# A change to a kernel

A Trainium2 kernel in raw Bass. Each change is traced through the code before it is run; then its result is given, and at the end why.

## The inputs

From the reference program:

~~~python
kernel_name = 'mk_decoder_postln_d2_seqx_r8_8b4b5c'
~~~

The reference program's inputs, by name, type and shape:

~~~text
x: float32 [4, 256, 256]
ctx_2048: float32 [4, 64, 256]
L0_attn_w_attn: float32 [256, 768]
L0_attn_b_attn: float32 [768]
L0_attn_w_proj: float32 [256, 256]
L0_attn_b_proj: float32 [256]
L0_xattn_Wq: float32 [256, 256]
L0_xattn_bq: float32 [256]
L0_xattn_Wk: float32 [256, 256]
L0_xattn_bk: float32 [256]
L0_xattn_Wv: float32 [256, 256]
L0_xattn_bv: float32 [256]
L0_xattn_Wo: float32 [256, 256]
L0_xattn_bo: float32 [256]
L0_ffn_router_w: float32 [256, 64]
L0_ffn_router_bias: float32 [64]
L0_ffn_wg: float32 [64, 256, 64]
L0_ffn_wu: float32 [64, 256, 64]
L0_ffn_wd: float32 [64, 64, 256]
L0_ffn_swg: float32 [2, 256, 256]
L0_ffn_swu: float32 [2, 256, 256]
L0_ffn_swd: float32 [2, 256, 256]
L1_attn_w_qkv: float32 [256, 768]
L1_attn_w_out: float32 [256, 256]
L1_xattn_Wq: float32 [256, 256]
L1_xattn_bq: float32 [256]
L1_xattn_Wkv: float32 [256, 512]
L1_xattn_bkv: float32 [512]
L1_xattn_Wp: float32 [256, 256]
L1_xattn_bp: float32 [256]
L1_ffn_gate_w: float32 [256, 8]
L1_ffn_w0: float32 [8, 256, 512]
L1_ffn_w1: float32 [8, 256, 512]
L1_ffn_wo: float32 [8, 512, 256]
L1_ffn_decoder_segment_ids: int32 [4, 256]
L1_ffn_decoder_positions: int32 [4, 256]
~~~

## The kernel

This version passes the check below. Parts that the changes do not touch are left out, as marked.

~~~python
import concourse.bass as bass
from concourse import mybir
from contextlib import ExitStack
BATCH, SEQ, DIM = 4, 256, 256
CTX = 64
HEADS, HEAD_DIM = 16, 16
TILE = 128
TILES = BATCH * SEQ // TILE
CHUNKS = DIM // TILE
GROUPS = HEADS // 4
SCALE = HEAD_DIM ** -0.5
EPS = 1e-5
RSQRT_SEED = 1597463007.0
# ... lines 14 to 20 left out
        self.experts, self.picks, self.hidden, self.stage = experts, picks, hidden, stage
        self.tiles = BATCH * SEQ * picks // TILE + experts
        assert self.tiles % 4 == 0
        self.hT_banks, self.y_banks = ((6, 4), (7, 5)) if hidden < 128 else ((6, 6), (7, 7))
MOE0, MOE1 = Moe(64, 4, 64, 0), Moe(8, 2, 512, 1)
# ... lines 26 to 31 left out
def decoder_kernel(nc: bass.Bass, t: dict, out: bass.AP, stages: int = 99):
    f32, bf16, f16 = mybir.dt.float32, mybir.dt.bfloat16, mybir.dt.float16
    i32, u32 = mybir.dt.int32, mybir.dt.uint32
    ALU, ACT, AX = mybir.AluOpType, mybir.ActivationFunctionType, mybir.AxisListType
    with ExitStack() as ctx:
# ... lines 37 to 61 left out
        x_res = sb("x_res", [128, TILES, DIM])
# ... lines 63 to 75 left out
        y_acc = sb("y_acc", [128, TILES, DIM])
# ... lines 77 to 81 left out
        spacer = sb("spacer", [128, 1])
        stats = sb("stats", [128, TILES, 6])
        mean_var = sb("mean_var", [128, TILES, 2])
        rs_bits = sb("rs_bits", [128, TILES], i32)
        rs_y, rs_t, rs_v = sb("rs_y", [128, TILES]), sb("rs_t", [128, TILES]), sb("rs_v", [128, TILES])
# ... lines 87 to 183 left out
        const_loaded, const_ready, x_loaded, ctx_loaded, stored = map(
            sem, ("const_loaded", "const_ready", "x_loaded", "ctx_loaded", "stored"))
# ... lines 186 to 188 left out
        class Signals:
            by_dma = ("sent", "loaded", "stored", "fetched")
            def __init__(self, sems, before=None):
                self.sems = sems
                self.before = before or {n: 0 if n in self.by_dma else 1 for n in sems}
            def __getitem__(self, name):
                return self.sems[name]
            def __call__(self, name, n, buf=None):
                done = self.before[name]
                s = self.sems[name] if buf is None else self.sems[name][buf]
                return s, n + done if done else n
# ... lines 200 to 211 stand in the diff
        SELF1 = CROSS0.after(attention_counts(GROUPS, ("k_psum", "v_psum", "k_ready", "max_ready")))
        CROSS1 = SELF1.after(attention_counts(HEADS, ("shift_ready", "q_ready", "oT_psum")))
# ... lines 214 to 220 stand in the diff
        moe_sems["loaded"] = [sem(f"ffn_loaded{i}") for i in range(4)]
        moe_sems["stored"] = [sem(f"ffn_stored{i}") for i in range(4)]
# ... lines 223 to 234 stand in the diff
        router_w = [sb(f"router_w{m.stage}", [128, CHUNKS, m.experts]) for m in (MOE0, MOE1)]
        router_bias = sb("router_bias", [128, 64])
        QKV1 = Signals({n: sem(f"self1_{n}") for n in ("tok_ready", "qkv_ready", "vT_psum")})
        PARTS1 = Signals({n: sem(f"parts1_{n}") for n in ("psum", "ready")})
        kv1_sems = {n: sem(f"kv1_{n}") for n in ("k_psum", "v_psum", "k_ready", "vq_ready", "vT_psum",
                                                 "v_ready", "zeroed")}
        ctx_sems = {n: sem(f"ctx_{n}") for n in ("T_psum", "T_ready", "k_psum", "v_psum", "k_ready", "v_ready", "zeroed", "step")}
        zeroed, qbias1_ready = sem("zeroed"), sem("qbias1_ready")
        LAST = (None, SELF0, CROSS0, FFN0, SELF1, CROSS1, FFN1)[min(stages, 6)]
        block = ctx.enter_context(nc.Block())
        def batches(eng, before, heads, after):
            before(0)
            with eng.Fori(0, BATCH - 1) as b:
                heads(b, True)
                before(b + 1)
                after(b)
            heads(BATCH - 1, False)
            after(BATCH - 1)
        class Steps:
            def __init__(self, eng, s, turn, steps):
                self.eng, self.s, self.steps, self.n = eng, s, steps, 0
                self.base = turn * steps if steps else 0
            def __call__(self, ins):
                self.n += 1
                ins.then_inc(self.s, 1)
                self.eng.wait_ge(self.s, self.base + self.n)
            def done(self):
                assert self.n == self.steps, self.n
# ... lines 263 to 266 left out
        def _(sp):
            def tile_traffic(sp, moe, S):
                def load(j, u):
                    sp.dma_start(xg[u], sorted_x[moe.stage][bass.ds(j * TILE, TILE), :]).then_inc(S["loaded"][u], 16)
                def turn(j, u, load_next=True, store_last=True):
                    if load_next:
                        sp.wait_ge(*S("t_psum", j + 1))
                        load(j + 4, u)
                    if store_last:
                        v = (u + 1) % 4
                        sp.wait_ge(*S("y_copied", j - 2))
                        sp.dma_start(sorted_y[moe.stage][bass.ds((j - 3) * TILE, TILE), :], y_tile[v])\
                          .then_inc(S["stored"][v], 16)
                sp.wait_ge(*S("sent", 16 * TILES * moe.picks))
# ... lines 281 to 289 left out
            sp.dma_start(const[:], t["const"][:, 0:C_CAUSAL1]).then_inc(const_loaded, 16)
            sp.dma_start(causal_f, t["const"][:, C_CAUSAL1:C_COLS]).then_inc(const_loaded, 16)
            sp.dma_start(x_res[:], t["x"].rearrange("(i p) d -> p i d", p=128)).then_inc(x_loaded, 16)
            def attention_weights(lot):
                for n in W_ATTN:
                    if W_ATTN[n] == lot:
                        sp.dma_start(w_in[n], t[n].rearrange("(c p) n -> p c n", p=128)).then_inc(w_loaded[lot], 16)
                for n in BIAS_COL:
                    if BIAS_COL[n] == lot:
                        sp.dma_start(bias_col[n], t[n]).then_inc(w_loaded[lot], 16)
                for n in BIAS_ROW:
                    if BIAS_ROW[n] == lot:
                        sp.dma_start(bias_row[n], t[n].partition_broadcast(128)).then_inc(w_loaded[lot], 16)
            attention_weights(0)
            sp.dma_start(ctx_tok[:], t["ctx_2048"].rearrange("(i p) d -> p i d", p=128)).then_inc(ctx_loaded, 16)
            attention_weights(1)
            sp.dma_start(router_w[0][:], t["L0_ffn_router_w"].rearrange("(c p) n -> p c n", p=128)).then_inc(router_loaded[0], 16)
            sp.dma_start(router_bias[:], t["L0_ffn_router_bias"].partition_broadcast(128)).then_inc(router_loaded[0], 16)
            sp.dma_start(router_w[1][:], t["L1_ffn_gate_w"].rearrange("(c p) n -> p c n", p=128)).then_inc(router_loaded[1], 16)
            for w, n in ((shared_in[0], "L0_ffn_swg"), (shared_in[1], "L0_ffn_swu"), (shared_out, "L0_ffn_swd")):
                sp.dma_start(w, t[n].rearrange("(c p) n -> p c n", p=128)).then_inc(shared_loaded, 16)
            sp.wait_ge(zeroed, 2)
            for m in (MOE0, MOE1):
                z = sorted_x[m.stage].rearrange("(p r) d -> p r d", p=128)
                for r in range(0, m.tiles, 8):
                    sp.dma_start(z[:, r:r + 8, :], zeros[:].unsqueeze(1).to_broadcast([128, 8, DIM])).then_inc(zero_filled, 16)
# ... lines 316 to 321 left out
            if stages >= 3:
                if stages >= 4:
                    sp.wait_ge(*FFN0("sum_psum", BATCH))
# ... lines 325 to 327 left out
            if stages >= 4:
                sp.wait_ge(*FFN0("y_psum", MOE0.tiles))
                for q in range(4):
                    sp.dma_start(expert_in[:, q * 4096:(q + 1) * 4096], t["expert_in1"][:, q * 4096:(q + 1) * 4096])\
                      .then_inc(expert_loaded[1], 16)
                for q in range(2):
                    sp.dma_start(expert_out[:, q * 4096:(q + 1) * 4096], t["expert_out1"][:, q * 4096:(q + 1) * 4096])\
# ... lines 335 to 343 stand in the diff
            def transposes(dst, src):
                for kc in range(CHUNKS):
                    for i in range(2):
                        last = tr(dst[:, kc * 256 + i * 128:kc * 256 + (i + 1) * 128],
                                  src[:, i, kc * 128:(kc + 1) * 128], ident)
                return last
            def features_out(dst, w, c0, src):
# ... lines 351 to 371 left out
            def project_out(S, b, wo):
                pe.wait_ge(*S("o_ready", (b + 1) * GROUPS))
                transposes(bank[X_BANK], o_tok).then_inc(S["oT_psum"], 1)
                pe.wait_ge(*S("oT_ready", b + 1))
                tokens_out(bank[PROJ_BANK], oT, wo, 0).then_inc(S["proj_psum"], 1)
# ... lines 377 to 379 left out
            def before(b):
# ... lines 381 to 386 left out
            def heads(b, more):
                pe.wait_ge(*S("q_ready", b + 1))
                for i in range(HEADS + 5):
                    if i < HEADS:
                        rr, c, m = head_rows(i)
                        if i % 8 == 0:
                            pe.wait_ge(*S("km_ready", b * CHUNKS + i // 8 + 1))
# ... lines 394 to 400 left out
                    if 2 <= i < HEADS + 2:
# ... lines 402 to 405 left out
                        elif h == 0:
                            pe.wait_ge(*S("y_ready", b))
# ... lines 408 to 411 left out
                    if 3 <= i < HEADS + 3:
                        h = i - 3
                        if h == 0:
                            pe.wait_ge(*S("v_ready", b + 1))
# ... lines 416 to 429 left out
            pe.wait_ge(*SELF0("x_ready", 1))
# ... lines 431 to 440 left out
            pe.wait_ge(ctx_sems["v_ready"], 1)
            S = CROSS0
            def before(b):
                transpose_in(S, b)
                features_out(bank[Q_BANK], w_in["L0_xattn_Wq"], 0, xT).then_inc(S["q_psum"], 1)
            def heads(b, more):
                pe.wait_ge(*S("q_ready", b + 1))
                pe.wait_ge(*S("km_ready", (b + 1) * CHUNKS))
                for i in range(GROUPS + 4):
                    if i < GROUPS:
                        rr, c, _ = head_rows(4 * i)
# ... lines 452 to 457 left out
                    if 2 <= i < GROUPS + 2:
# ... lines 459 to 462 left out
                        elif g == 0:
                            pe.wait_ge(*S("y_ready", b))
# ... lines 465 to 469 left out
                    if 3 <= i < GROUPS + 3:
                        g = i - 3
                        if g == 0:
                            pe.wait_ge(*S("v_ready", b + 1))
# ... lines 474 to 484 left out
            def router(S, moe):
                def before(b):
# ... lines 487 to 497 left out
            def count_tokens(S, moe):
                E = moe.experts
                pe.wait_ge(*S("mask_ready", 1))
# ... lines 501 to 511 left out
            def expert_tiles(S, moe):
                H = moe.hidden
# ... lines 514 to 517 left out
                def experts(row, j, n):
                    src = tile_expert[0:1, row, bass.ds(j, n)]
                    _, v = nc.values_load_multi_w_load_instructions(
                        src, engines=PEe, min_val=0, max_val=(moe.experts - 1) >> row,
                        skip_runtime_bounds_check_because="routing clamps them to the experts there are")
                    return v
                def turn(j, u, e_gu, e_d, first=True, second=True, third=True, fourth=True):
# ... lines 525 to 529 left out
                    if second:
                        a = (u + 1) % 2
                        pe.wait_ge(*S("t_ready", j))
                        for n in range(1 if small else 2):
                            for kc in range(CHUNKS):
                                dst = bank[2 + a + 2 * n][:, 0:(2 * H if small else H)]
# ... lines 536 to 563 left out
                with pe.Fori(1, moe.tiles // 4) as q:
                    j = q * 4
                    _, e = nc.values_load_multi_w_load_instructions(
# ... lines 567 to 583 left out
            def before(b):
# ... lines 585 to 617 left out
            def full_heads(S, b, quantised):
                vv, pT = (v32_b, probsT_b) if quantised else (v32, probsT)
                for i in range(HEADS + 5):
# ... lines 621 to 658 left out
                    if 3 <= i < HEADS + 3:
                        h = i - 3
                        if h == 0 and not quantised:
                            pe.wait_ge(*S("v_ready", b + 1))
# ... lines 663 to 673 left out
            pe.wait_ge(*FFN0("x_ready", 1))
            S = SELF1
            def before(b):
                transpose_in(S, b)
                for n, bk, done in ((1, K_BANK, "k_psum"), (0, Q_BANK, "q_psum"), (2, V_BANK, "v_psum")):
                    if n == 2:
                        pe.wait_ge(*S("o_ready", b * GROUPS))
                    tokens_out(bank[bk], xT, w_in["L1_attn_w_qkv"], n * DIM).then_inc(S[done], 1)
# ... lines 682 to 684 left out
            def after(b):
                pe.wait_ge(*S("oT_ready", b + 1))
                tokens_out(bank[PROJ_BANK], oT, w_in["L1_attn_w_out"], 0).then_inc(S["proj_psum"], 1)
# ... lines 688 to 691 left out
            pe.wait_ge(*SELF1("x_ready", 1))
# ... lines 693 to 710 left out
            pe.wait_ge(kv1_sems["v_ready"], 1)
# ... lines 712 to 715 left out
            def before(b):
# ... lines 717 to 727 left out
            pe.wait_ge(*CROSS1("x_ready", 1))
# ... lines 729 to 734 left out
        def _(act):
            A = nc.scalar.activation
            def rows_in(S, b):
                act.wait_ge(*S("xT_psum", b))
                act.wait_ge(*S("xbo_ready", b))
                A(xb, x_res[:, bass.ds(b * 2, 2), :], ACT.Copy).then_inc(S["xb_ready"], 1)
# ... lines 741 to 749 left out
            def group_out(S, b, g, done):
                act.wait_ge(*S("pv_psum", done))
# ... lines 752 to 754 left out
            def outputs_T(S, b, bias):
                act.wait_ge(*S("oT_psum", b + 1))
                for c in range(CHUNKS):
                    last = A(oT[:, c, :], bank[X_BANK][:, c * 256:(c + 1) * 256], ACT.Identity, bias=bias[:, c:c + 1])
                last.then_inc(S["oT_ready"], 1)
# ... lines 760 to 763 left out
            def before(b):
# ... lines 765 to 770 left out
                last.then_inc(S["v_ready"], 1)
# ... lines 772 to 790 left out
            act.wait_ge(*SELF0("x_ready", 1))
# ... lines 792 to 805 left out
            last.then_inc(ctx_sems["v_ready"], 1)
            S = CROSS0
            def before(b):
                rows_T(S, b)
                query_out(S, b, qbias[1])
            def heads(b, more):
                for g in range(GROUPS + 3):
# ... lines 813 to 815 left out
                    if 2 <= g < GROUPS + 2:
                        act.wait_ge(*S("pT_psum", b * GROUPS + g - 1))
                        if g >= 4:
# ... lines 819 to 824 stand in the diff
            rows_in(S, 0)
            batches(act, before, heads, lambda b: outputs_T(S, b, bias_col["L0_xattn_bv"]))
            if stages == 2:
                return
            def route_exp(S, moe):
                act.wait_ge(*S("exp_in", 1))
                A(expw[:, :, 0:moe.experts], expw[:, :, 0:moe.experts], ACT.Exp).then_inc(S["exp_ready"], 1)
            def expert_tiles(S, moe):
                H = moe.hidden
                def turn(j, u, first=True, second=True, early=False):
# ... lines 835 to 840 left out
                    if second:
                        a = (u + 1) % 2
                        act.wait_ge(*S("gu_psum", j))
                        if not early:
                            act.wait_ge(*S("h_ready", j - 2))
                        A(silu_g[a][:, 0:H], bank[2 + a][:, 0:H], ACT.Silu).then_inc(S["act_ready"], 1)
                for j in range(4):
                    turn(j, j, second=j >= 1, early=j < 2)
                with act.Fori(1, moe.tiles // 4) as q:
# ... lines 850 to 856 stand in the diff
                def before(b):
                    act.wait_ge(*S("xT_psum", b + 1))
# ... lines 859 to 868 stand in the diff
            def before(b):
                act.wait_ge(*S("xT_s_psum", b + 1))
                act.wait_ge(*S("g_psum", b * 4))
                A(xT_s.rearrange("p c n -> p (c n)"), bank[SX_BANK][:], ACT.Copy).then_inc(S["xT_s_ready"], 1)
            def hidden(b, more):
                if more:
# ... lines 875 to 890 left out
            act.wait_ge(*FFN0("x_ready", 1))
            S = SELF1
            def before(b):
# ... lines 894 to 900 left out
            def heads(b, more):
                for h in range(HEADS + 3):
                    if h == 1:
# ... lines 904 to 908 left out
                        last.then_inc(S["v_ready"], 1)
                    if h < HEADS:
# ... lines 911 to 913 left out
                        for i in range(2):
                            last = A(probs[h % 3][:, i * SEQ:(i + 1) * SEQ], bank[S_BANKS[h % 3]][:, i * SEQ:(i + 1) * SEQ],
# ... lines 916 to 921 stand in the diff
            rows_in(S, 0)
            batches(act, before, heads, lambda b: None)
            if stages == 4:
                return
            act.wait_ge(*SELF1("x_ready", 1))
            def parts_out(dst, lot, first, last):
# ... lines 928 to 933 left out
            A(v32_b[:, :, :, 0:HEAD_DIM], bank[Q_BANK][:].rearrange("p (i h d) -> p i h d", i=2, h=HEADS), ACT.Copy)\
                .then_inc(kv1_sems["v_ready"], 1)
            parts_out(k_parts, 0, 0, 4)
            S = CROSS1
            def heads(b, more):
                parts_out(q_parts, b + 1, 0, 4)
                for h in range(HEADS + 3):
# ... lines 941 to 946 left out
                    if h < HEADS:
# ... lines 948 to 950 left out
                        for i in range(2):
                            last = A(probs[h % 3][:, i * SEQ:(i + 1) * SEQ], bank[S_BANKS[h % 3]][:, i * SEQ:(i + 1) * SEQ],
                                     ACT.Exp, bias=shift[:, h, i:i + 1], scale=q_scale[:, i, h:h + 1],
# ... lines 954 to 959 stand in the diff
            def after(b):
                act.wait_ge(*S("oT_psum", b + 1))
                for c in range(CHUNKS):
                    last = A(oT[:, c, :], bank[X_BANK][:, c * 256:(c + 1) * 256], ACT.Copy, scale=v_scale[:, c:c + 1])
                last.then_inc(S["oT_ready"], 1)
            rows_in(S, 0)
            batches(act, lambda b: rows_T(S, b), heads, after)
            if stages == 5:
# ... lines 968 to 974 stand in the diff
        def _(dve):
            V = nc.vector
            def normalise_group(S, b, g, step, summed=False):
# ... lines 978 to 982 left out
                else:
                    step(V.reciprocal(inv, o[:, :, :, HEAD_DIM]))
# ... lines 985 to 1021 stand in the diff
            V.tensor_copy(causal_b[:], const[:, C_CAUSAL:C_CAUSAL + 128]).then_inc(const_ready, 1)
            V.tensor_copy(tri_b[:], const[:, C_TRI:C_TRI + 128])
# ... lines 1024 to 1031 left out
            V.tensor_scalar(qbias[0][:], bias_col["L0_attn_b_attn"][:, 0:2], SCALE, None, ALU.mult).then_inc(const_ready, 1)
            S = SELF0
            def before(b):
                dve.wait_ge(*S("k_psum", b + 1))
                dve.wait_ge(*S("km_ready", b * CHUNKS))
                for c in range(CHUNKS):
                    last = V.tensor_scalar(kT[:, c, :], bank[K_BANK][:, c * 256:(c + 1) * 256],
                                           bias_col["L0_attn_b_attn"][:, 2 + c:3 + c], None, ALU.add)
# ... lines 1040 to 1046 stand in the diff
                        V.tensor_reduce(neg_max[:, h, 0:1], s[:, 0:128], AX.X, ALU.max, negate=True)
                        V.tensor_reduce(neg_max[:, h, 1:2], s[:, 128:384], AX.X, ALU.max, negate=True)\
                            .then_inc(S["max_ready"], 1)
# ... lines 1050 to 1052 left out
                            dve.wait_ge(*S("pv_psum", b * HEADS + h - 3))
                        V.tensor_copy(probsT[h % 2][:, 0:384], bank[PT_BANKS[h % 2]][:, 0:384]).then_inc(S["pT_ready"], 1)
                    if h >= 8 and h % 4 == 0:
# ... lines 1056 to 1063 stand in the diff
            V.tensor_scalar(qbias[1][:], bias_col["L0_xattn_bq"], SCALE, None, ALU.mult).then_inc(qbias1_ready, 1)
            V.memset(v32[:, 0], 0.0).then_inc(ctx_sems["zeroed"], 1)
# ... lines 1066 to 1070 left out
            dve.wait_ge(ctx_sems["v_ready"], 1)
            S = CROSS0
            def before(b):
                for a in range(2):
                    pp = slice(64 * a, 64 * a + 64)
                    last = V.tensor_copy(v32[pp, 0, a::2, 0:HEAD_DIM],
                                         cv[pp, bass.ds(b, 1), :].rearrange("p o (h a d) -> p (o h) a d", a=2, d=HEAD_DIM)[:, :, a, :])
# ... lines 1078 to 1084 stand in the diff
                            dve.wait_ge(*S("pT_psum", b * GROUPS + 1))
                        s = bank[S_BANKS[i % 3]][:].rearrange("p (i m k) -> p i m k", i=2, m=4)
                        m = neg_max[:, 4 * i:4 * i + 4, :].rearrange("p m i -> p i m")
                        step(V.tensor_reduce(m, s, AX.X, ALU.max, negate=True))
                        V.tensor_tensor(probs[i % 3][:].rearrange("p (i m k) -> p i m k", i=2, m=4), s,
                                        m.unsqueeze(3).to_broadcast([128, 2, 4, CTX]), ALU.add)\
                            .then_inc(S["shift_ready"], 1)
                    if i >= 4:
# ... lines 1093 to 1100 stand in the diff
                E, K = moe.experts, moe.picks
                TK = TILES * K
# ... lines 1103 to 1105 left out
                each_pick = lambda x: x.unsqueeze(2).to_broadcast([128, TILES, K, E])
                if moe is MOE0:
# ... lines 1108 to 1120 left out
                with nc.allow_low_precision("the mask is 0 or 1"):
                    V.tensor_reduce(mask_b[:, :, 0:E], oh.rearrange("p (i k) e -> p i e k", k=K), AX.X, ALU.add)\
                        .then_inc(S["mask_ready"], 1)
                beside(1)
                step(V.tensor_reduce(row_t[0], lg, AX.X, ALU.max))
                V.tensor_tensor(ew, lg, row_t[0].unsqueeze(2).to_broadcast([128, TILES, E]), ALU.subtract)\
                    .then_inc(S["exp_in"], 1)
                dve.wait_ge(*S("exp_ready", 1))
# ... lines 1129 to 1135 left out
                dve.wait_ge(*S("rank_psum", 1))
                cnt, tiles, upto, first, _ = [c[:, 0:E] for c in counts]
# ... lines 1138 to 1150 left out
                dve.sem_inc(S["placed"], 1)
# ... lines 1152 to 1154 left out
                V.tensor_scalar(e_diag, ident, e_col[1], None, ALU.mult).then_inc(S["e_ready"], 1)
                beside(3)
                dve.wait_ge(*S("e_psum", 1))
# ... lines 1158 to 1166 left out
                dve.sem_inc(S["routed"], 1)
            def expert_tiles(S, moe):
                H = moe.hidden
                small = moe is MOE0
                def turn(j, u, second=True, third=True, fourth=True, early=0, stored=None):
                    if second:
# ... lines 1173 to 1181 left out
                        else:
                            V.tensor_tensor(hid[a], silu_g[a], bank[4 + a][:], ALU.mult).then_inc(S["h_ready"], 1)
                    if third:
# ... lines 1185 to 1187 left out
                        if small:
                            V.tensor_scalar(hidT[u % 2][:, 0:128], bank[moe.hT_banks[u % 2]][:, 0:128], tile_half[:, bass.ds(j - 2, 1)],
                                            None, ALU.mult).then_inc(S["hT_ready"], 1)
                        else:
                            V.tensor_copy(hidT[u % 2], bank[moe.hT_banks[0]][:]).then_inc(S["hT_ready"], 1)
                    if fourth:
                        v = (u + 1) % 4
                        dve.wait_ge(*S("y_psum", j - 2))
                        if early == 0:
                            dve.wait_ge(*S("stored", (j - 3) // 4 * 16 if stored is None else stored, v))
# ... lines 1198 to 1205 left out
                for u in range(3):
                    turn(moe.tiles + u, u, second=u == 0, third=u <= 1)
            def combine(S, moe, step):
                for n in range(TILES * moe.picks):
                    i, k = n // moe.picks, n % moe.picks
                    dve.wait_ge(*S("fetched", 16 * (n // 8 + 1), n % 8))
                    ins = V.scalar_tensor_tensor(y_acc[:, i, :], y_pick[n % 8], pick_w[:, i, k:k + 1], y_acc[:, i, :],
# ... lines 1213 to 1221 stand in the diff
                    V.tensor_copy(logits[:, bass.ds(b * 2, 2), 0:moe.experts],
                                  bank[K_BANK][:, 0:128].rearrange("p (i e) -> p i e", i=2)[:, :, 0:moe.experts])\
                        .then_inc(S["logit_ready"], 1)
                dve.wait_ge(*S("logit_ready", BATCH))
            S = FFN0
            collect_logits(S, MOE0)
            dve.wait_ge(router_loaded[0], 32)
            step = Steps(dve, steps["ffn0"], 0, None)
# ... lines 1230 to 1242 left out
            route(S, MOE0, step, lambda n: parts[n]())
            summed(1)
            for b in (2, 3):
                hidden(b)
                summed(b)
# ... lines 1248 to 1254 stand in the diff
                for st in range(2):
                    last = V.transpose(dst[st].rearrange("p a j i -> p j a i"),
                                       src[:, st, :].rearrange("p (j d) -> p j d", d=HEAD_DIM).unsqueeze(2)
                                       .to_broadcast([128, HEADS, 2, HEAD_DIM]))
                return last
            def by_head(src, dst, step):
                step(blocks_T(src, dup))
                for st in range(2):
                    last = V.tensor_scalar(dst(st), dup[st][:, 0], parity[:, 0:1], None, ALU.mult)
                step(last)
# ... lines 1265 to 1272 stand in the diff
                                              AX.X, ALU.max, negate=True)
                        if quantised:
                            step(ins)
                            ins = V.tensor_tensor(shift[:, h, :], neg_max[:, h, :], q_scale[:, :, h], ALU.mult)
                        ins.then_inc(S["max_ready"], 1)
                    if 2 <= h < HEADS + 2:
                        if quantised:
                            dve.wait_ge(*S("shift_ready", b * HEADS + h - 1))
                        else:
                            dve.wait_ge(*S("pT_psum", b * HEADS + h - 1))
                        if h >= 4:
                            dve.wait_ge(*S("pv_psum", b * HEADS + h - 3))
                        if quantised:
                            with nc.allow_low_precision("whole numbers up to 255 are exact"):
                                V.tensor_scalar(probsT_b[h % 2], p_shifted[h % 2], ROUND, None, ALU.subtract)\
                                    .then_inc(S["pT_ready"], 1)
                        else:
                            V.tensor_copy(probsT[h % 2], bank[PT_BANKS[h % 2]][:]).then_inc(S["pT_ready"], 1)
                    if h >= 8 and h % 4 == 0:
                        normalise_group(S, b, h // 4 - 2, step, summed=quantised)
# ... lines 1293 to 1298 left out
            def before(b):
                step = Steps(dve, steps["self1_in"], b, 3)
                dve.wait_ge(*QKV1("tok_ready", b * 3 + 1))
                dve.wait_ge(*S("km_ready", b * CHUNKS))
# ... lines 1303 to 1305 left out
                for n, src, dst in ((1, q_tok, dup), (2, v_tok, dup_v)):
                    dve.wait_ge(*QKV1("tok_ready", b * 3 + n + 1))
                    step(blocks_T(src, dst))
                    dve.sem_inc(QKV1["qkv_ready"], 1)
# ... lines 1310 to 1316 stand in the diff
                by_head(o_tok, by_pos(oT), step)
# ... lines 1318 to 1325 stand in the diff
            step = Steps(dve, steps["kv1"], 0, None)
            V.memset(v32_b, 0.0).then_inc(kv1_sems["zeroed"], 1)
            heads_of = lambda x: x.rearrange("p i (h d) -> p i h d", h=HEADS)
            def quantise(x, s, step):
                step(V.tensor_reduce(s, heads_of(x), AX.X, ALU.max, apply_absolute_value=True))
                step(V.tensor_scalar(s, s, 1 / LEVELS, 1e-8, ALU.mult, ALU.max))
# ... lines 1332 to 1343 left out
            rows = k_int.rearrange("p i (h d) -> p (i h) d", h=HEADS)
# ... lines 1345 to 1368 left out
            def before(b):
                step = Steps(dve, steps["cross1_in"], b, 7)
# ... lines 1371 to 1376 left out
                with nc.allow_low_precision("whole numbers up to 127 are exact"):
                    step(V.tensor_scalar(expanded, q_int.rearrange("p i (h d) -> p (i h) d", h=HEADS).unsqueeze(2)
                                         .to_broadcast([128, 2 * HEADS, 4, HEAD_DIM]), ROUND - LEVELS, ROUND,
                                         ALU.max, ALU.subtract))
                dve.sem_inc(S["k_ready"], 1)
# ... lines 1382 to 1392 stand in the diff
            collect_logits(S, MOE1)
            V.tensor_copy(y_acc[:], x_res[:]).then_inc(S["y_init"], 1)
            step = Steps(dve, steps["ffn1"], 0, None)
            route(S, MOE1, step)
# ... lines 1397 to 1403 stand in the diff
            for signals in (SELF0, FFN0, QKV1, PARTS1):
                for n, s in signals.sems.items():
                    if n not in signals.by_dma:
                        pool.sem_inc(s, 1)
            def residual_rows(S, b, bias):
                pool.wait_ge(*S("xb_ready", b + 1))
                pool.wait_ge(*S("y_ready", b))
                P.tensor_tensor(xbo[:], xb[:], bias[:].unsqueeze(1).to_broadcast([128, 2, DIM]), ALU.add)\
                    .then_inc(S["xbo_ready"], 1)
            def masked_keys(S, b, src, n):
                for c in range(CHUNKS):
                    P.tensor_tensor(kTm[:, c, :, 0:n], src(c).to_broadcast([128, 4, n]),
                                    head_mask.unsqueeze(2).to_broadcast([128, 4, n]), ALU.mult)\
                        .then_inc(S["km_ready"], 1)
# ... lines 1418 to 1435 left out
            def send_rows(S, moe):
                pool.wait_ge(*S("placed", 1))
                pool.wait_ge(zero_filled, 16 * (MOE0.tiles + MOE1.tiles) // 8)
                for n in range(TILES * moe.picks):
                    P.indirect_dma_start(out=sorted_x[moe.stage],
                                         out_offset=bass.IndirectOffsetOnAxis(ap=pos[:, n:n + 1], axis=0),
                                         in_=x_res[:, n // moe.picks, :], in_offset=None).then_inc(S["sent"], 16)
            def fetch_outputs(S, moe):
                for v in range(4):
                    pool.wait_ge(*S("stored", 16 * moe.tiles // 4, v))
# ... lines 1446 to 1456 left out
            with pool.Fori(0, BATCH) as b:
                pool.wait_ge(*S("k_ready", b + 1))
                for st in range(2):
# ... lines 1460 to 1464 left out
                    last.then_inc(S["km_ready"], 1)
# ... lines 1466 to 1529 left out
~~~

## The check

Each version is built for the chip and then run in the instruction-level simulator with its race detector on. The run must end, and the outputs must be finite and agree with the reference within bounds. A version can fail by a data race, a semaphore race, a deadlock, NaN or inf, wrong values, a read of memory that it has not written, or a refusal by the build. The simulator fills memory that was never written with NaN and refuses most reads of bytes that still belong to an earlier tile. The race detector takes semaphore waits and drains, with what follows from them, as order. Queue order serves between TensorE's matmuls and transposes, except in the row-tile case below; on another engine it does not order a compute instruction's write after an earlier compute instruction's read, whatever the distance. It also counts as data races, when nothing orders them, two engines on one PSUM bank and 32-partition quadrant, reads included; two matmuls from different row tiles of one tiling mode into one bank and quadrant; and two Pool instructions in which different Q7 cores both read or both write the same 16 partitions, the cores being counted from each operand's start partition. A wait on an engine's compute instruction covers its earlier compute instructions. Most reads of SBUF or PSUM bytes last written under another tensor's name are refused, padding included.

## Change 1, to the kernel above

~~~diff
--- before.py
+++ after.py
@@ -200,12 +200,12 @@
             def after(self, counts):
                 return Signals(self.sems, {n: self.before[n] + counts.get(n, 0) for n in self.sems})
         once = ("xb_ready", "xbo_ready", "xT_psum", "xT_ready", "q_psum", "k_psum", "v_psum", "q_ready", "k_ready",
-                "v_ready", "oT_psum", "oT_ready", "proj_psum", "y_ready", "stats_ready")
+                "v_ready", "oT_psum", "oT_ready", "proj_psum", "y_ready")
         per_group = ("ot_ready", "back_psum", "o_ready")
         per_head = ("s_psum", "max_ready", "shift_ready", "p_ready", "pT_psum", "pT_ready", "pv_psum")
         def attention_counts(n, never):
             c = {**{k: BATCH for k in once}, **{k: BATCH * GROUPS for k in per_group}, **{k: BATCH * n for k in per_head},
-                 "km_ready": BATCH * CHUNKS, "x_ready": 1}
+                 "km_ready": BATCH * CHUNKS, "x_ready": 2}
             return {k: v for k, v in c.items() if k not in never}
         SELF0 = Signals({n: sem(f"att_{n}") for n in once + per_group + per_head + ("km_ready", "x_ready")})
         CROSS0 = SELF0.after(attention_counts(HEADS, ("shift_ready",)))
@@ -214,7 +214,7 @@
         per_batch = ("xb_ready", "xT_psum", "xT_ready", "logit_psum", "logit_ready")
         shared_batch = ("xb_s_ready", "xT_s_psum", "xT_s_ready", "y_init", "sum_psum")
         shared = ("g_psum", "silu_ready", "hid_ready")
-        single = ("mask_ready", "exp_in", "exp_ready", "rank_psum", "e_ready", "e_psum", "routed", "x_ready", "stats_ready", "placed")
+        single = ("mask_ready", "exp_in", "exp_ready", "rank_psum", "e_ready", "e_psum", "routed", "x_ready", "placed")
         per_tile = ("t_psum", "t_ready", "gu_psum", "act_ready", "h_ready", "hT_psum", "hT_ready", "y_psum", "y_copied")
         rows0 = TILES * MOE0.picks
         moe_sems = {n: sem(f"ffn_{n}") for n in per_batch + shared_batch + shared + single + per_tile + ("sent", "summed")}
@@ -223,12 +223,12 @@
         moe_sems["fetched"] = [sem(f"ffn_fetched{i}") for i in range(8)]
         FFN0 = Signals(moe_sems)
         FFN1 = FFN0.after({**{n: BATCH for n in per_batch + shared_batch}, **{n: BATCH * SHARED_HIDDEN // 128 for n in shared},
-                           **{n: 1 for n in single}, **{n: MOE0.tiles for n in per_tile},
+                           **{n: 1 for n in single}, "x_ready": 2, **{n: MOE0.tiles for n in per_tile},
                            "sent": 16 * rows0, "summed": rows0, "loaded": 16 * MOE0.tiles // 4,
                            "stored": 16 * MOE0.tiles // 4, "fetched": 16 * rows0 // 8})
         steps = {n: sem(f"{n}_step") for n in (
-            "self0_norm", "cross0_heads", "cross0_norm", "ffn0", "self1_out", "self1_in", "self1_norm", "kv1",
-            "cross1_heads", "cross1_in", "cross1_norm", "ffn1")}
+            "self0_norm", "cross0_heads", "ffn0", "self1_out", "self1_in", "self1_norm", "kv1",
+            "cross1_heads", "cross1_in", "ffn1", "ln", "early_ln")}
         zero_filled, shared_loaded = sem("zero_filled"), sem("shared_loaded")
         expert_loaded = [sem("expert_loaded0"), sem("expert_loaded1")]
         router_loaded = [sem("router_loaded0"), sem("router_loaded1")]
@@ -335,9 +335,12 @@
                       .then_inc(expert_loaded[1], 16)
             if stages >= 6:
                 tile_traffic(sp, MOE1, FFN1)
+            rows_out, early = out.rearrange("(i p) d -> p i d", p=128), TILES - 2
             sp.wait_ge(*LAST("x_ready", 1))
-            sp.dma_start(out.rearrange("(i p) d -> p i d", p=128), x_res[:]).then_inc(stored, 16)
-            sp.wait_ge(stored, 16)
+            sp.dma_start(rows_out[:, 0:early], x_res[:, 0:early]).then_inc(stored, 16)
+            sp.wait_ge(*LAST("x_ready", 2))
+            sp.dma_start(rows_out[:, early:TILES], x_res[:, early:TILES]).then_inc(stored, 16)
+            sp.wait_ge(stored, 32)
         @block.tensor
         def _(pe):
             mm, tr = nc.tensor.matmul, nc.tensor.transpose
@@ -819,6 +822,7 @@
                             act.wait_ge(*S("pv_psum", b * GROUPS + g - 3))
                         A(probsT[g % 2], bank[PT_BANKS[g % 2]][:], ACT.Copy).then_inc(S["pT_ready"], 1)
                     if more and g == 2:
+                        act.wait_ge(*CROSS0("x_ready", 0))
                         rows_in(S, b + 1)
                     if g >= 3:
                         group_out(S, b, g - 3, b * GROUPS + g - 2)
@@ -850,7 +854,7 @@
                     for u in range(4):
                         turn(q * 4 + u, u)
                 turn(moe.tiles, 0, first=False)
-            def router_rows(S):
+            def router_rows(S, prior):
                 def rows(b):
                     act.wait_ge(*S("xT_psum", b))
                     A(xb, x_res[:, bass.ds(b * 2, 2), :], ACT.Copy).then_inc(S["xb_ready"], 1)
@@ -859,10 +863,14 @@
                     act.wait_ge(*S("logit_psum", b))
                     A(xT.rearrange("p c n -> p (c n)"), bank[X_BANK][:], ACT.Copy).then_inc(S["xT_ready"], 1)
                 rows(0)
-                batches(act, before, lambda b, more: rows(b + 1) if more else None, lambda b: None)
+                def next_rows(b, more):
+                    if more:
+                        act.wait_ge(*prior("x_ready", 2))
+                        rows(b + 1)
+                batches(act, before, next_rows, lambda b: None)
             S = FFN0
             act.wait_ge(*CROSS0("x_ready", 1))
-            router_rows(S)
+            router_rows(S, CROSS0)
             def shared_rows(b):
                 act.wait_ge(*S("xT_s_psum", b))
                 A(xb_s, x_res[:, bass.ds(b * 2, 2), :], ACT.Copy).then_inc(S["xb_s_ready"], 1)
@@ -916,6 +924,7 @@
                                      ACT.Exp, bias=neg_max[:, h, i:i + 1])
                         last.then_inc(S["p_ready"], 1)
                     if more and h == 8:
+                        act.wait_ge(*FFN0("x_ready", 2))
                         rows_in(S, b + 1)
                     if h >= 6 and h % 4 == 2:
                         group_out(S, b, h // 4 - 1, b * HEADS + h - 2)
@@ -954,6 +963,7 @@
                                      accum_out=row_sum[:, h, i:i + 1])
                         last.then_inc(S["p_ready"], 1)
                     if more and h == 8:
+                        act.wait_ge(*CROSS1("x_ready", 0))
                         rows_in(S, b + 1)
                     if h >= 6 and h % 4 == 2:
                         group_out(S, b, h // 4 - 1, b * HEADS + h - 2)
@@ -968,7 +978,7 @@
                 return
             S = FFN1
             act.wait_ge(*CROSS1("x_ready", 1))
-            router_rows(S)
+            router_rows(S, CROSS1)
             route_exp(S, MOE1)
             expert_tiles(S, MOE1)
         @block.vector
@@ -985,37 +995,50 @@
                 V.tensor_tensor(o_tok[:, :, g * 64:(g + 1) * 64].rearrange("p i (m d) -> p i m d", m=4),
                                 o[:, :, :, 0:HEAD_DIM], inv.unsqueeze(3).to_broadcast([128, 2, 4, HEAD_DIM]), ALU.mult)\
                     .then_inc(S["o_ready"], 1)
-            def normalise(src, dst, n, step, done):
-                V.memset(spacer[:], 0.0)
-                for i in range(n):
-                    last = V.bn_aggr(mean_var[:, i, :], stats[:, i, :])
-                step(last)
-                v, bits, y, r = rs_v[:, 0:n], rs_bits[:, 0:n], rs_y[:, 0:n], rs_t[:, 0:n]
-                step(V.tensor_scalar(v, mean_var[:, 0:n, 1], EPS, None, ALU.add))
-                step(V.tensor_scalar(bits, v.bitcast(i32), 1, None, ALU.logical_shift_right))
-                step(V.tensor_scalar(y.bitcast(i32), bits, -1.0, RSQRT_SEED, ALU.mult, ALU.add))
-                for _ in range(3):
+            def norm_part(part, tiles, step, done=None):
+                t0, t1 = tiles[0], tiles[-1] + 1
+                v, bits, y, r = rs_v[:, t0:t1], rs_bits[:, t0:t1], rs_y[:, t0:t1], rs_t[:, t0:t1]
+                if part == 0:
+                    for i in tiles:
+                        last = V.bn_stats(stats[:, i, :], y_acc[:, i, :])
+                    step(last)
+                elif part == 1:
+                    V.memset(spacer[:], 0.0)
+                    for i in tiles:
+                        last = V.bn_aggr(mean_var[:, i, :], stats[:, i, :])
+                    step(last)
+                elif part == 2:
+                    step(V.tensor_scalar(v, mean_var[:, t0:t1, 1], EPS, None, ALU.add))
+                    step(V.tensor_scalar(bits, v.bitcast(i32), 1, None, ALU.logical_shift_right))
+                    step(V.tensor_scalar(y.bitcast(i32), bits, -1.0, RSQRT_SEED, ALU.mult, ALU.add))
+                elif part < 6:
                     step(V.tensor_tensor(r, y, y, ALU.mult))
                     step(V.tensor_tensor(r, r, v, ALU.mult))
                     step(V.tensor_scalar(r, r, -0.5, 1.5, ALU.mult, ALU.add))
                     step(V.tensor_tensor(y, y, r, ALU.mult))
-                for i in range(n):
-                    last = V.tensor_scalar(dst(i), src(i), mean_var[:, i, 0:1], rs_y[:, i:i + 1],
-                                           ALU.subtract, ALU.mult)
-                last.then_inc(done, 1)
+                else:
+                    for i in tiles:
+                        last = V.tensor_scalar(x_res[:, i, :], y_acc[:, i, :], mean_var[:, i, 0:1], rs_y[:, i:i + 1],
+                                               ALU.subtract, ALU.mult)
+                    if done is None:
+                        step(last)
+                    else:
+                        last.then_inc(done, 1)
+            def normalise(tiles, step, done=None):
+                for part in range(7):
+                    norm_part(part, tiles, step, done)
+            EARLY, LATE = tuple(range(TILES - 2)), (TILES - 2, TILES - 1)
+            def early_norm(S, h, step):
+                if 2 <= h < 9:
+                    norm_part(h - 2, EARLY, step, S["x_ready"])
+            def late_norm(S, stage):
+                dve.wait_ge(*S("y_ready", BATCH))
+                normalise(LATE, Steps(dve, steps["ln"], stage, 17), S["x_ready"])
             def add_rows(S, b):
                 dve.wait_ge(*S("proj_psum", b + 1))
                 dve.wait_ge(*S("xbo_ready", b + 1))
                 V.tensor_tensor(y_acc[:, bass.ds(b * 2, 2), :], bank[PROJ_BANK][:].rearrange("p (i d) -> p i d", i=2),
                                 xbo, ALU.add).then_inc(S["y_ready"], 1)
-            def layernorm_all(S, step):
-                if S in (FFN0, FFN1):
-                    dve.wait_ge(*S("stats_ready", 1))
-                else:
-                    for i in range(TILES):
-                        last = V.bn_stats(stats[:, i, :], y_acc[:, i, :])
-                    step(last)
-                normalise(lambda i: y_acc[:, i, :], lambda i: x_res[:, i, :], TILES, step, S["x_ready"])
             dve.wait_ge(const_loaded, 32)
             V.tensor_copy(ident_b[:], ident).then_inc(const_ready, 1)
             V.tensor_copy(ident_h[:], ident).then_inc(const_ready, 1)
@@ -1040,7 +1063,10 @@
                 last.then_inc(S["k_ready"], 1)
             def heads(b, more):
                 step = Steps(dve, steps["self0_norm"], b, GROUPS)
+                early = Steps(dve, steps["early_ln"], 0, 17)
                 for h in range(HEADS + 5):
+                    if not more:
+                        early_norm(S, h, early)
                     if h < HEADS:
                         dve.wait_ge(*S("s_psum", b * HEADS + h + 1))
                         s = bank[S_BANKS[h % 3]]
@@ -1056,8 +1082,7 @@
                         normalise_group(S, b, h // 4 - 2, step)
                 step.done()
             batches(dve, before, heads, lambda b: add_rows(S, b))
-            dve.wait_ge(*S("y_ready", BATCH))
-            layernorm_all(S, Steps(dve, steps["self0_norm"], 1, BATCH * GROUPS))
+            late_norm(S, 0)
             if stages == 1:
                 return
             dve.wait_ge(w_loaded[1], LOADS[1])
@@ -1078,7 +1103,10 @@
                 last.then_inc(S["v_ready"], 1)
             def heads(b, more):
                 step = Steps(dve, steps["cross0_heads"], b, 2 * GROUPS)
+                early = Steps(dve, steps["early_ln"], 1, 17)
                 for i in range(GROUPS + 4):
+                    if not more:
+                        early_norm(S, i + 2, early)
                     if i < GROUPS:
                         dve.wait_ge(*S("s_psum", b * GROUPS + i + 1))
                         if i == 3:
@@ -1093,8 +1121,7 @@
                         normalise_group(S, b, i - 4, step)
                 step.done()
             batches(dve, before, heads, lambda b: add_rows(S, b))
-            dve.wait_ge(*S("y_ready", BATCH))
-            layernorm_all(S, Steps(dve, steps["cross0_norm"], 0, None))
+            late_norm(S, 1)
             if stages == 2:
                 return
             def route(S, moe, step, beside=lambda n: None):
@@ -1213,9 +1240,8 @@
                                                  ALU.mult, ALU.add)
                     ins.then_inc(S["summed"], 1)
                     dve.wait_ge(*S("summed", n + 1))
-                    if k == moe.picks - 1:
-                        last = V.bn_stats(stats[:, i, :], y_acc[:, i, :])
-                last.then_inc(S["stats_ready"], 1)
+                    if n % (2 * moe.picks) == 2 * moe.picks - 1:
+                        normalise((i - 1, i), step, S["x_ready"] if i >= TILES - 3 else None)
             def collect_logits(S, moe):
                 with dve.Fori(0, BATCH) as b:
                     dve.wait_ge(*S("logit_psum", b + 1))
@@ -1248,7 +1274,6 @@
             expert_tiles(S, MOE0)
             dve.wait_ge(*S("y_init", BATCH))
             combine(S, MOE0, step)
-            layernorm_all(S, step)
             if stages == 3:
                 return
             def blocks_T(src, dst):
@@ -1265,8 +1290,11 @@
                 for st in range(2):
                     last = V.scalar_tensor_tensor(dst(st), dup[st][:, 1], parity[:, 1:2], dst(st), ALU.mult, ALU.add)
                 step(last)
-            def full_heads(S, b, step, quantised):
+            def full_heads(S, b, step, quantised, more):
+                early = Steps(dve, steps["early_ln"], 3 if quantised else 2, 17)
                 for h in range(HEADS + 5):
+                    if not more:
+                        early_norm(S, h, early)
                     if h < HEADS:
                         dve.wait_ge(*S("s_psum", b * HEADS + h + 1))
                         ins = V.tensor_reduce(neg_max[:, h, :], bank[S_BANKS[h % 3]][:].rearrange("p (i k) -> p i k", i=2),
@@ -1310,7 +1338,7 @@
                 step.done()
             def heads(b, more):
                 step = Steps(dve, steps["self1_norm"], b, GROUPS)
-                full_heads(S, b, step, False)
+                full_heads(S, b, step, False, more)
                 step.done()
                 dve.wait_ge(*S("o_ready", (b + 1) * GROUPS))
                 step = Steps(dve, steps["self1_out"], b, 3)
@@ -1318,8 +1346,7 @@
                 dve.sem_inc(S["oT_ready"], 1)
                 step.done()
             batches(dve, before, heads, lambda b: add_rows(S, b))
-            dve.wait_ge(*S("y_ready", BATCH))
-            layernorm_all(S, Steps(dve, steps["self1_norm"], 1, BATCH * GROUPS))
+            late_norm(S, 2)
             if stages == 4:
                 return
             S = CROSS1
@@ -1382,11 +1409,10 @@
                 step.done()
             def heads(b, more):
                 step = Steps(dve, steps["cross1_heads"], b, HEADS + GROUPS)
-                full_heads(S, b, step, True)
+                full_heads(S, b, step, True, more)
                 step.done()
             batches(dve, before, heads, lambda b: add_rows(S, b))
-            dve.wait_ge(*S("y_ready", BATCH))
-            layernorm_all(S, Steps(dve, steps["cross1_norm"], 0, None))
+            late_norm(S, 3)
             if stages == 5:
                 return
             S = FFN1
@@ -1397,7 +1423,6 @@
             expert_tiles(S, MOE1)
             dve.wait_ge(*S("y_init", 1))
             combine(S, MOE1, step)
-            layernorm_all(S, step)
         @block.gpsimd
         def _(pool):
             P = nc.gpsimd
~~~

### Trace

1. Hunks in order.
- `attention_counts`: `stats_ready` goes, and `x_ready` becomes 2 per attention stage.
- `single`: `stats_ready` goes.
- `FFN1`: `"x_ready": 2` is added. In `steps`, four names go or merge, and `ln` and `early_ln` arrive.
- SP: the output DMA splits into tiles 0..5 after `x_ready` 1 and tiles 6, 7 after 2; `stored` reaches 32.
- Activation: waits on `x_ready` are added before `rows_in(S, b + 1)` in CROSS0, SELF1 and CROSS1; `router_rows` takes `prior`.
- Vector: `normalise` is cut into seven parts; `early_norm` runs over tiles 0..5 inside the last batch, `late_norm` over 6, 7.
- `combine` normalises pairs. `full_heads` takes `more`. The `layernorm_all` calls go.
- Memory touched: `y_acc`, `x_res`, `stats`, `mean_var`, `rs_*`, `spacer`. No allocation is added except semaphores.

2. Semaphore offsets. SELF0 starts with 1 from the pool's `sem_inc`, so its `x_ready` signals are values 2 and 3. `CROSS0("x_ready", 0)` gives `3 + 0`, which is both SELF0 signals. CROSS0 reaches 5. `router_rows(S, CROSS0)` waits for `3 + 2 = 5`. SELF1 reaches 7, and `CROSS1("x_ready", 0)` waits for 7. CROSS1 reaches 9. FFN0 goes 1 to 3, `FFN0("x_ready", 2)` waits for 3, and FFN1 has base 3 and ends at 5. All agree. Only the Vector engine increments after the initial pool increment.

3. Step counts. Parts 0 to 5 make 1 + 1 + 3 + 4·3 = 17 steps, and part 6 increments `x_ready` instead when `done` is given. `Steps(..., turn, 17)` has bases 0, 17, 34, 51 for `early_ln` and likewise for `ln`. The `Steps` object made with `more` true never increments. SELF0 calls parts at h = 2..8. CROSS0 calls `early_norm(S, i + 2, early)` for i = 0..7, and i = 0..6 give parts 0..6. No part is lost.

4. Does early normalisation overwrite an `x_res` row still to be read? In batch 3 it writes tiles 0..5. Activation reads tiles 6, 7 for that batch. Its reads of 0..5 ended before `xb_ready` 3, then the pool gave `xbo_ready` 3, which `add_rows(S, 2)` awaited. `batches` puts `after(2)` before `heads(3, False)`, so the order holds. The residual uses `xb`, not `x_res`.

5. Is `y_acc` ready for part 0? `add_rows(S, 2)` writes tiles 4, 5. In CROSS0, i = 0 starts `V.bn_stats(stats[:, i, :], y_acc[:, i, :])` with no wait between. Tiles 0..3 come first, so four Vector instructions separate the write from the read of tile 4. The Trainium skill's vector page reports a stale read between consecutive instructions and says that one intervening Vector op removes it. The check denies queue order to a write after a read at any distance; it does not say that of a read after a write. The existing `V.memset(spacer[:], 0.0)` is a separating instruction of the same sort. Here the separation is four. In SELF0 and SELF1 the score reductions of h = 0, 1 stand between as well. In CROSS1 `step(ins)` at h = 0 waits on a later Vector instruction, which covers it. The CROSS0 case rests on distance alone and remains the main risk.

6. Tiles 6, 7. `late_norm` waits for `y_ready` BATCH, directly after `add_rows(S, 3)`, so its immediate read is covered. `mean_var` and `rs_y` use slices 6:8, disjoint from 0:6. Each write in the chain follows a `step`.

7. Reuse in the next stage. CROSS0's `rows_in(S, 0)` reads tiles 0, 1 after SELF0 `x_ready` 1. Rows 1 to 3 follow the wait for 3. CROSS0 `add_rows(0)` overwrites `y_acc` tiles 0, 1, whose reads ended before the first signal. `add_rows(3)` overwrites 6, 7 after Activation's wait for the second, through `xb_ready`, the pool and `xbo_ready`. The early writes of `stats` follow the same chain.

8. Does a weaker `x_ready` 1 free a PSUM bank too soon? `pe.wait_ge(*SELF0("x_ready", 1))` once implied that `add_rows(3)` had finished reading `PROJ_BANK`; now it can pass earlier. The context matmuls at lines 431 to 440 are left out, so their banks are not visible. Printed order gives a hint: `before(b + 1)` fills `K_BANK` before `after(b)` writes `PROJ_BANK`, with no wait in `project_out` for its reader, so that bank should differ from `PROJ_BANK`. The wait `y_ready` b at the transposes of head 0 suggests that `PROJ_BANK` is shared with a bank written there, and CROSS0 keeps it with the right base. No printed line shows a clash. SELF1 to CROSS1 has the same shape, with `Q_BANK` for the values.

9. Pool and `xbo`: `residual_rows` waits for `y_ready` b with the earlier stages' count. The weaker signal does not expose `xbo`, which `add_rows(3)` reads.

10. FFN stages. With 4 picks, n = 7, 15, 23, 31 give pairs (0,1), (2,3), (4,5), (6,7). With 2 picks, n = 3, 7, 11, 15 do. `i >= TILES - 3` means i = 5 and 7: two signals. The last sum is awaited by `summed` n + 1 before bn_stats. `x_res` rows were sent by `send_rows` before SP's `sent` wait, upstream of `fetched`. The shared expert reads `x_res` after `router_rows`, hence after both signals.

11. FFN1's `V.tensor_copy(y_acc[:], x_res[:])` follows `collect_logits`, whose last logits follow Activation's wait for CROSS1's second signal. Both the read of `x_res` 6, 7 and the overwrite of `y_acc` 6, 7 are ordered.

12. Deadlock? Each added Activation wait needs a `late_norm` or `combine` that the Vector engine issues before that stage's batches. None depends on the later rows. SP's first output wait precedes nothing that the second pair needs.

13. Weighing. Counts, indices and values agree. Two risks remain: the unawaited read of `y_acc` 4, 5 in CROSS0, and the hidden context banks after the weaker signal. The riskiest new access is that read; the four bn_stats on tiles 0..3 in `for i in tiles:` close it by distance. The forecast is a pass, with a data race as the alternative.

Verdict before the run: it passes the check (chance of passing: 68 in 100).

### Result

The version failed with a data race.

~~~text
RaceCondition: Single-core race (core 0)
READ(y_acc) without proper synchronization with prior op WRITE(y_acc) which is DVE instruction #190, but this READ is only synchronized with DVE instructions through #189.
Prior Instruction I-5160 : DVE TensorTensor out=[dt.float32@y_acc_set:R[DVE_tmp_5167][[2048, 128], [1, 512]]] in=[dt.float32@bank6_set:[[512, 128], [1, 512]], dt.float32@work_set+512:[[14340, 128], [1, 512]]] op=AluOpType.add  update:S[att_y_ready]++1
Current Instruction I-5181 : DVE BNStats out=[dt.float32@stats_set+24:[[48, 128], [1, 6]]] in=[dt.float32@y_acc_set+1024:[[2048, 128], [1, 256]]] 
~~~

## Trying a fix

The message sets the `bn_stats` read of `y_acc` tile 4 (offset 1024 = 4·256) against DVE #190, a 512-wide add from bank 6 that increments `att_y_ready`: an `add_rows`, and tiles 4, 5 belong to b = 2. Its number is low enough that this is likely SELF0, which step 5 cleared by the reductions between, not CROSS0. Intervening instructions give no order: the read is covered only through #189. The change moved part 0 from behind `y_ready` BATCH into the last `heads`, where `early_norm` waits for nothing. The read needs the third `y_ready` of its stage. Since `after(2)` precedes `heads(3, False)`, that signal needs no later work. A wait in `early_norm` at h = 2 serves SELF0, CROSS0, SELF1 and CROSS1 alike; `late_norm` and `combine` already wait.

~~~diff
--- before.py
+++ after.py
@@ -1030,4 +1030,6 @@
             EARLY, LATE = tuple(range(TILES - 2)), (TILES - 2, TILES - 1)
             def early_norm(S, h, step):
+                if h == 2:
+                    dve.wait_ge(*S("y_ready", BATCH - 1))
                 if 2 <= h < 9:
                     norm_part(h - 2, EARLY, step, S["x_ready"])
~~~

In SELF0 the wait asks for 1 + 3 = 4, and later stages add four each, so it covers `add_rows(2)` before every part 0. The fourth increment follows the wait on the same engine, so neither a deadlock nor a semaphore race should arise. The remaining risk is a fault the first one hid: `x_ready` 1 now comes before `add_rows(3)`, and the context matmuls behind it stand in left-out lines. The printed bank uses make a clash unlikely. Chance of passing: 82 in 100.

The patched version failed with a data race.

~~~text
RaceCondition: Single-core race (core 0)
WRITE(work) without proper synchronization with prior op READ(work) which is Pool instruction #32, but this WRITE is only synchronized with Pool instructions through #31.
Prior Instruction I-7765 :  PL TensorTensor wait:S[att_y_ready]>=R[Pool_tmp_7762] out=[dt.float32@work_set+512:[[14340, 128], [1, 512]]] in=[dt.float32@work_set:[[14340, 128], [1, 512]], dt.float32@w_region_set+4364:[[7700, 128], [0, 2], [1, 256]]] op=AluOpType.add  update:S[att_xbo_ready]++1
Current Instruction I-4034 : ACT Activation wait:S[ffn_xT_psum]>=1 out=[dt.float32@work_set:[[14340, 128], [1, 512]]] in=[dt.float32@x_res_set:[[2048, 128], [1, 512]], 0, 1, 0] func=ActivationFunctionType.Copy  update:S[ffn_xb_ready]++1
~~~

### A second try, on top of the first

The first fault is gone; one that it hid now shows. The prior instruction is the addition in `residual_rows`: Pool #32 reads `xb` at `work` offset 0, writes `xbo` at 512 and increments `att_xbo_ready`. The current one increments `ffn_xb_ready`: the copy into `xb` in `router_rows`, likely FFN0's `rows(0)` behind `CROSS0("x_ready", 1)`. That signal once followed `add_rows(3)`, which awaits `xbo_ready` 4. The change's `early_norm` gives it inside `heads(3, False)`, ordered only after `xbo_ready` 3, so Pool's fourth addition can still be reading. The write needs the prior stage's fourth `xbo_ready`. `rows_in` has that wait; `rows` lacks it. Waiting before `rows(0)` in `router_rows` mends FFN0 and FFN1 and leaves the late normalisation out of it, where `x_ready` 2 would not.

~~~diff
--- before.py
+++ after.py
@@ -863,4 +863,5 @@
                     act.wait_ge(*S("logit_psum", b))
                     A(xT.rearrange("p c n -> p (c n)"), bank[X_BANK][:], ACT.Copy).then_inc(S["xT_ready"], 1)
+                act.wait_ge(*prior("xbo_ready", BATCH))
                 rows(0)
                 def next_rows(b, more):
~~~

For CROSS0 the wait asks for 5 + 4 = 9, the total of two stages after the pool's initial 1; for CROSS1 it asks for 17. The fourth addition needs only the last `xb_ready` and `y_ready` 3, both given earlier, so no deadlock follows, and no later increment comes before the wait. The remaining risk is the same weakening where FFN0 passes to SELF1: buffers in `work` may overlap `y_pick` there, and the layout is left out. Chance of passing: 66 in 100.

The patched version passed the check.

The pass confirms both waits together; neither was run in a passing version without the other, and the patched version was not run on a chip. The `xbo_ready` wait supplies the missing order between Pool's read and the Activation write of `xb`, and gives up only starting that copy before Pool's fourth addition. The `y_ready` wait satisfies the checker's order; CROSS1, already covered by `step(ins)`, did not need it. The early normalisation stays.

## Why change 1 failed

Rule, from the check's text: semaphore waits, drains and what follows from them are order; Vector queue order is not. In the kernel before the change `dve.wait_ge(*S("y_ready", BATCH))` preceded `layernorm_all`.

The second fault is a write after another engine's read: Activation may overwrite `xb` only after a signal that follows Pool's last read. The old `x_ready` 1 came after `add_rows(3)` and carried that order to `router_rows`.

On a chip the Trainium skill's VectorE page reports that one intervening Vector op removes the stale read. At least four stand between here (the `bn_stats` of tiles 0 to 3), so for the first race that measurement points to the checker alone objecting. No chip run of this kernel is shown.

The trace in hindsight. Step 5 found the kind of pair, and step 13 closed it falsely: "the four bn_stats on tiles 0..3 ... close it by distance". Step 5 took the missing mention of read-after-write as leave, although the check lists waits and drains as order and grants queue order to TensorE only. The `spacer` memset is no precedent: `step(last)` already waits before `bn_aggr`. Step 5 also dismissed SELF0 on account of its reductions, which carry no wait on the add. Its CROSS1 argument is sound, since `step(ins)` at h = 0 covers the add.

Step 9 checked `xbo` and missed `xb`; step 8 asked what the weaker signal frees, but only for PSUM banks. Step 1 also miscounts, with no effect on the result: two names leave `steps`, `cross0_norm` and `cross1_norm`, not four.

To carry over. When work moves ahead of a same-engine wait, find for each tile it reads a semaphore wait or a drain covering the last write, since this checker gives Vector distance no credit; and when a signal fires earlier, list every buffer whose reuse it used to guard.
